# PSUM bank assignment and read-back semaphores for the embedding select and lookup-transpose stages

A Trainium2 kernel in raw Bass, reviewed for correctness before it was run.

## The reference

~~~python
import numpy as np
import jax
import jax.numpy as jnp
def _softmax(x, axis=-1):
    return jax.nn.softmax(x, axis=axis)
def _gelu(x):
    return jax.nn.gelu(x, approximate=True)
def _silu(x):
    return jax.nn.silu(x)
def _sigmoid(x):
    return jax.nn.sigmoid(x)
def _layernorm(x, axis=-1, eps=1e-05):
    m = jnp.mean(x, axis=axis, keepdims=True)
    v = jnp.var(x, axis=axis, keepdims=True)
    return (x - m) / jnp.sqrt(v + eps)
def _scatter_add(tgt, idx, src, axis=0):
    return tgt.at[idx].add(src)
def _segment_sum(src, seg, n):
    return jax.ops.segment_sum(src, seg, n)
kernel_name = 'mk_dlrm_tower_d1_rec_r8_754774'
def setup_inputs(seed: int=0):
    np.random.seed(seed)
    _w = jnp.asarray
    def _rec_inputs():
        import jax
        import jax.numpy as jnp
        _tk = jax.random.key(seed)
        dense_ctx = jax.random.normal(jax.random.fold_in(_tk, 190), (512, 16), jnp.float32)
        ids = jnp.stack([jax.random.randint(jax.random.fold_in(_tk, 200 + f), (512,), 0, v, jnp.int32) for f, v in enumerate([1250, 1000, 12500, 1250, 125000, 1000, 12500, 1000, 1000, 1250, 1000, 12500, 12500, 12500, 12500, 1250, 1000, 1000, 1250, 12500, 12500, 1250, 1250, 1250, 1250, 1000, 1250])], axis=1)
        tbl_0 = 0.05 * jax.random.normal(jax.random.fold_in(_tk, 500 + 0), (1250, 128), jnp.float32)
        tbl_1 = 0.05 * jax.random.normal(jax.random.fold_in(_tk, 500 + 1), (1000, 128), jnp.float32)
        tbl_2 = 0.05 * jax.random.normal(jax.random.fold_in(_tk, 500 + 2), (12500, 128), jnp.float32)
        tbl_3 = 0.05 * jax.random.normal(jax.random.fold_in(_tk, 500 + 3), (1250, 128), jnp.float32)
        tbl_4 = 0.05 * jax.random.normal(jax.random.fold_in(_tk, 500 + 4), (125000, 128), jnp.float32)
        tbl_5 = 0.05 * jax.random.normal(jax.random.fold_in(_tk, 500 + 5), (1000, 128), jnp.float32)
        tbl_6 = 0.05 * jax.random.normal(jax.random.fold_in(_tk, 500 + 6), (12500, 128), jnp.float32)
        tbl_7 = 0.05 * jax.random.normal(jax.random.fold_in(_tk, 500 + 7), (1000, 128), jnp.float32)
        tbl_8 = 0.05 * jax.random.normal(jax.random.fold_in(_tk, 500 + 8), (1000, 128), jnp.float32)
        tbl_9 = 0.05 * jax.random.normal(jax.random.fold_in(_tk, 500 + 9), (1250, 128), jnp.float32)
        tbl_10 = 0.05 * jax.random.normal(jax.random.fold_in(_tk, 500 + 10), (1000, 128), jnp.float32)
        tbl_11 = 0.05 * jax.random.normal(jax.random.fold_in(_tk, 500 + 11), (12500, 128), jnp.float32)
        tbl_12 = 0.05 * jax.random.normal(jax.random.fold_in(_tk, 500 + 12), (12500, 128), jnp.float32)
        tbl_13 = 0.05 * jax.random.normal(jax.random.fold_in(_tk, 500 + 13), (12500, 128), jnp.float32)
        tbl_14 = 0.05 * jax.random.normal(jax.random.fold_in(_tk, 500 + 14), (12500, 128), jnp.float32)
        tbl_15 = 0.05 * jax.random.normal(jax.random.fold_in(_tk, 500 + 15), (1250, 128), jnp.float32)
        tbl_16 = 0.05 * jax.random.normal(jax.random.fold_in(_tk, 500 + 16), (1000, 128), jnp.float32)
        tbl_17 = 0.05 * jax.random.normal(jax.random.fold_in(_tk, 500 + 17), (1000, 128), jnp.float32)
        tbl_18 = 0.05 * jax.random.normal(jax.random.fold_in(_tk, 500 + 18), (1250, 128), jnp.float32)
        tbl_19 = 0.05 * jax.random.normal(jax.random.fold_in(_tk, 500 + 19), (12500, 128), jnp.float32)
        tbl_20 = 0.05 * jax.random.normal(jax.random.fold_in(_tk, 500 + 20), (12500, 128), jnp.float32)
        tbl_21 = 0.05 * jax.random.normal(jax.random.fold_in(_tk, 500 + 21), (1250, 128), jnp.float32)
        tbl_22 = 0.05 * jax.random.normal(jax.random.fold_in(_tk, 500 + 22), (1250, 128), jnp.float32)
        tbl_23 = 0.05 * jax.random.normal(jax.random.fold_in(_tk, 500 + 23), (1250, 128), jnp.float32)
        tbl_24 = 0.05 * jax.random.normal(jax.random.fold_in(_tk, 500 + 24), (1250, 128), jnp.float32)
        tbl_25 = 0.05 * jax.random.normal(jax.random.fold_in(_tk, 500 + 25), (1000, 128), jnp.float32)
        tbl_26 = 0.05 * jax.random.normal(jax.random.fold_in(_tk, 500 + 26), (1250, 128), jnp.float32)
        _rk = jax.random.fold_in(_tk, 7)
        W_top1 = 0.0521996 * jax.random.normal(jax.random.fold_in(_tk, 801), (367, 512), jnp.float32)
        W_top2 = 0.0441942 * jax.random.normal(jax.random.fold_in(_tk, 802), (512, 256), jnp.float32)
        W_top3 = 0.0625 * jax.random.normal(jax.random.fold_in(_tk, 803), (256, 1), jnp.float32)
        b_top1 = jnp.zeros((512,), jnp.float32)
        b_top2 = jnp.zeros((256,), jnp.float32)
        return (dense_ctx, ids, tbl_0, tbl_1, tbl_2, tbl_3, tbl_4, tbl_5, tbl_6, tbl_7, tbl_8, tbl_9, tbl_10, tbl_11, tbl_12, tbl_13, tbl_14, tbl_15, tbl_16, tbl_17, tbl_18, tbl_19, tbl_20, tbl_21, tbl_22, tbl_23, tbl_24, tbl_25, tbl_26, W_top1, b_top1, W_top2, b_top2, W_top3)
    dense_ctx, ids, tbl_0, tbl_1, tbl_2, tbl_3, tbl_4, tbl_5, tbl_6, tbl_7, tbl_8, tbl_9, tbl_10, tbl_11, tbl_12, tbl_13, tbl_14, tbl_15, tbl_16, tbl_17, tbl_18, tbl_19, tbl_20, tbl_21, tbl_22, tbl_23, tbl_24, tbl_25, tbl_26, W_top1, b_top1, W_top2, b_top2, W_top3 = _rec_inputs()
    def _L0_rec_setup():
        import jax, jax.numpy as jnp
        import numpy as np
        def _tri_indices(num_feas):
            return np.array([i * num_feas + j for j in range(1, num_feas) for i in range(j)], dtype=np.int32)
        key = jax.random.key(seed)
        batch, num_feas, embed_dim = (2048, 27, 128)
        inputs = jax.random.normal(key, (batch, num_feas, embed_dim), dtype=jnp.float32)
        return {'inputs': inputs, 'num_feas': num_feas}
    _L0_rec_all = _L0_rec_setup()
    _L0_rec_in = {k: v for k, v in _L0_rec_all.items() if k in ()}
    del _L0_rec_all
    return {'dense_ctx': dense_ctx, 'ids': ids, 'tbl_0': tbl_0, 'tbl_1': tbl_1, 'tbl_2': tbl_2, 'tbl_3': tbl_3, 'tbl_4': tbl_4, 'tbl_5': tbl_5, 'tbl_6': tbl_6, 'tbl_7': tbl_7, 'tbl_8': tbl_8, 'tbl_9': tbl_9, 'tbl_10': tbl_10, 'tbl_11': tbl_11, 'tbl_12': tbl_12, 'tbl_13': tbl_13, 'tbl_14': tbl_14, 'tbl_15': tbl_15, 'tbl_16': tbl_16, 'tbl_17': tbl_17, 'tbl_18': tbl_18, 'tbl_19': tbl_19, 'tbl_20': tbl_20, 'tbl_21': tbl_21, 'tbl_22': tbl_22, 'tbl_23': tbl_23, 'tbl_24': tbl_24, 'tbl_25': tbl_25, 'tbl_26': tbl_26, 'W_top1': W_top1, 'b_top1': b_top1, 'W_top2': W_top2, 'b_top2': b_top2, 'W_top3': W_top3}
def reference(dense_ctx, ids, tbl_0, tbl_1, tbl_2, tbl_3, tbl_4, tbl_5, tbl_6, tbl_7, tbl_8, tbl_9, tbl_10, tbl_11, tbl_12, tbl_13, tbl_14, tbl_15, tbl_16, tbl_17, tbl_18, tbl_19, tbl_20, tbl_21, tbl_22, tbl_23, tbl_24, tbl_25, tbl_26, W_top1, b_top1, W_top2, b_top2, W_top3):
    import jax
    import jax.numpy as jnp
    def _L0_rec_ref(inputs, num_feas):
        import jax, jax.numpy as jnp
        import numpy as np
        def _tri_indices(num_feas):
            return np.array([i * num_feas + j for j in range(1, num_feas) for i in range(j)], dtype=np.int32)
        dot = jnp.einsum('bnd,bmd->bnm', inputs, inputs)
        idx = jnp.asarray(_tri_indices(num_feas))
        flat = dot.reshape(inputs.shape[0], num_feas * num_feas)
        return flat[:, idx]
    e = jnp.stack([tbl_0[ids[:, 0]], tbl_1[ids[:, 1]], tbl_2[ids[:, 2]], tbl_3[ids[:, 3]], tbl_4[ids[:, 4]], tbl_5[ids[:, 5]], tbl_6[ids[:, 6]], tbl_7[ids[:, 7]], tbl_8[ids[:, 8]], tbl_9[ids[:, 9]], tbl_10[ids[:, 10]], tbl_11[ids[:, 11]], tbl_12[ids[:, 12]], tbl_13[ids[:, 13]], tbl_14[ids[:, 14]], tbl_15[ids[:, 15]], tbl_16[ids[:, 16]], tbl_17[ids[:, 17]], tbl_18[ids[:, 18]], tbl_19[ids[:, 19]], tbl_20[ids[:, 20]], tbl_21[ids[:, 21]], tbl_22[ids[:, 22]], tbl_23[ids[:, 23]], tbl_24[ids[:, 24]], tbl_25[ids[:, 25]], tbl_26[ids[:, 26]]], axis=1)
    z = _L0_rec_ref(e, 27)
    z = z.reshape(z.shape[0], -1)
    h = jnp.concatenate([z, dense_ctx], axis=1)
    h = jnp.maximum(h @ W_top1 + b_top1, 0.0)
    h = jnp.maximum(h @ W_top2 + b_top2, 0.0)
    y = h @ W_top3
    return y
_drawn_inputs = setup_inputs
def setup_inputs(seed=0):
    import zlib
    import numpy as np
    out = dict(_drawn_inputs(seed))
    spreads = {'b_top1': (0.0, 0.1), 'b_top2': (0.0, 0.1)}
    factors = {}
    for name, (base, spread) in spreads.items():
        noise = np.random.default_rng([zlib.crc32(name.encode()), seed]).standard_normal(out[name].shape)
        drawn = base * np.exp(spread * noise) if base else spread * noise
        out[name] = jnp.asarray(drawn.astype(out[name].dtype))
    for name, factor in factors.items():
        out[name] = (out[name] * factor).astype(out[name].dtype)
    return out
~~~

## The kernel before

This version passed the check below.

~~~python
from contextlib import ExitStack
import concourse.bass as bass
import concourse.mybir as mybir
import numpy as np
FP32 = mybir.dt.float32
FP32R = mybir.dt.float32r
INT32 = mybir.dt.int32
ALU = mybir.AluOpType
ACT = mybir.ActivationFunctionType
P = 128
BATCH = 512
DIM = 128
ROWS = [1250, 1000, 12500, 1250, 125000, 1000, 12500, 1000, 1000, 1250, 1000, 12500, 12500, 12500,
        12500, 1250, 1000, 1000, 1250, 12500, 12500, 1250, 1250, 1250, 1250, 1000, 1250]
NF = len(ROWS)
DENSE = 16
H1, H2 = 512, 256
TILES = BATCH // P
CHUNK = 125
SELECTED = sorted(sorted(range(NF), key=lambda f: (ROWS[f], f))[:8], key=lambda f: (ROWS[f], f))
LOOKED_UP = [f for f in range(NF) if f not in SELECTED]
SLOTS = LOOKED_UP + SELECTED
NS, NL = len(SELECTED), len(LOOKED_UP)
CHUNKS = [ROWS[f] // CHUNK for f in SELECTED]
MAX_CHUNKS = max(CHUNKS)
FIRST_CHUNK = [sum(CHUNKS[:k]) for k in range(NS + 1)]
FIRST_ONEHOT = [FIRST_CHUNK[k] - k for k in range(NS + 1)]
CHUNK_OF = [FIRST_CHUNK[k] + c for k in range(NS) for c in range(CHUNKS[k] - 1)]
SIZES = sorted(set(CHUNKS))
PER_BANK = 4
LOOKUP_GROUPS = [list(range(g, min(g + PER_BANK, NL))) for g in range(0, NL, PER_BANK)]
NG = len(LOOKUP_GROUPS)
QUAD = 32
SIDE = P // QUAD
GROUPS = P // SIDE
STEP_GROUPS = 8
STEPS = GROUPS // STEP_GROUPS
WIDTH = 4
def pack_plan():
    copies, pairs = [], []
    blocks = range(1, NF, WIDTH)
    for b0 in blocks:
        rows = min(WIDTH, NF - b0)
        copies.append((b0 * QUAD, QUAD, rows, b0))
        pairs += [(a, b) for b in range(b0, b0 + rows) for a in range(b0)]
    for r in range(1, WIDTH):
        inner = [b0 for b0 in blocks if b0 + r < NF]
        copies.append(((1 + r) * QUAD + 1, WIDTH * (QUAD + 1), len(inner), r))
        pairs += [(b0 + x, b0 + r) for b0 in inner for x in range(r)]
    return copies, pairs
COPIES, PAIRS = pack_plan()
NPAIRS = NF * (NF - 1) // 2
FEATURES = NPAIRS + DENSE
K1 = -(-FEATURES // P)
K2, K3 = H1 // P, H2 // P
WRITTEN = [sum(count * width for _, _, count, width in COPIES[:n]) for n in range(len(COPIES) + 1)]
COPIES_OF = [min(n for n, w in enumerate(WRITTEN) if w >= min((k + 1) * P, NPAIRS)) for k in range(K1)]
ROOM = max(first + step * count for first, step, count, _ in COPIES)
WARM_UP = 10
LATE = 0
ONEHOT_RING = 10
TABLE_RING = 2
IDS_RING = 3
FEED_RING = 2
def feature_rows():
    at = []
    for a, b in PAIRS:
        i, j = sorted((SLOTS[a], SLOTS[b]))
        at.append(j * (j - 1) // 2 + i)
    return at + list(range(NPAIRS, FEATURES))
def schedule():
    lookups = [("transpose", t, g) for t in range(TILES) for g in range(NG)]
    order = []
    def add(*steps):
        for step in steps:
            if step[0] == "gram" and step[2] == 0:
                while lookups and lookups[0][1] <= step[1]:
                    order.append(lookups.pop(0))
            order.append(step)
    def add_lookups():
        order.append(lookups.pop(0))
    for k in range(NS):
        add(("select", k))
        if k >= LATE:
            add_lookups()
    for t in range(TILES):
        for c in range(STEPS):
            add(("gram", t, c))
            if lookups and lookups[0][1] <= t + 1:
                add_lookups()
            if t == TILES - 1:
                add(*[[("features", t - 1)], [("layer1", t - 1)], [], [("layer2", t - 1), ("layer3", t - 1)]][c])
            elif t:
                add(("features layer1 layer2 layer3".split()[c], t - 1))
    add(*[(stage, TILES - 1) for stage in ("features", "layer1", "layer2", "layer3")])
    return order
SCHEDULE = schedule()
FEED = {step: n for n, step in enumerate(s for s in SCHEDULE if s[0] in ("select", "transpose"))}
def tower(nc, dense, ids, ids_rows, tables, w1, b1, w2, b2, w3, out):
    with ExitStack() as ctx:
        def sb(name, shape, dt=FP32):
            return ctx.enter_context(nc.sbuf_tensor(name, shape, dt))
        def ps(name, shape):
            return ctx.enter_context(nc.psum_tensor(name, shape, FP32))
        def sem(name):
            return ctx.enter_context(nc.semaphore(name))
        ids_sb = sb("ids_sb", [P, TILES, NF], INT32)
        rows_sb = sb("rows_sb", [P, TILES, NL, DIM])
        ids_all = sb("ids_all", [CHUNK, IDS_RING, BATCH], INT32)
        raw = sb("raw", [CHUNK, TABLE_RING, MAX_CHUNKS * DIM])
        hi = sb("hi", [CHUNK, TABLE_RING, MAX_CHUNKS * DIM], FP32R)
        lo = sb("lo", [CHUNK, TABLE_RING, MAX_CHUNKS * DIM], FP32R)
        onehot = sb("onehot", [CHUNK, ONEHOT_RING, BATCH], FP32R)
        onehot_last = sb("onehot_last", [CHUNK, 2, BATCH], FP32R)
        distance = sb("distance", [CHUNK, BATCH])
        number_i = sb("number_i", [CHUNK, 2, MAX_CHUNKS], INT32)
        number = sb("number", [CHUNK, 2, MAX_CHUNKS])
        minus_last = sb("minus_last", [CHUNK, 2])
        embT = sb("embT", [P, TILES, GROUPS, SIDE, QUAD])
        identity = sb("identity", [P, P])
        blocks = sb("blocks", [P, GROUPS, NF])
        square = sb("square", [P, ROOM])
        feats = sb("feats", [P, 2, K1 * P])
        featsT = sb("featsT", [P, K1 * P])
        h1T = sb("h1T", [P, K2 * P])
        h2T = sb("h2T", [P, K3 * P])
        y_sb = sb("y_sb", [1, BATCH])
        w1_sb = sb("w1_sb", [P, K1, H1])
        w2_sb = sb("w2_sb", [P, K2, H2])
        w3_sb = sb("w3_sb", [P, K3])
        b1_sb = sb("b1_sb", [P, K2])
        b2_sb = sb("b2_sb", [P, K3])
        feed = ps("feed", [P, FEED_RING, BATCH])
        gram = ps("gram", [P, 2, 2, BATCH])
        mlp = ps("mlp", [P, 2, BATCH])
        ids_in = sem("ids_in")
        gathered = [[sem(f"gathered_{t}_{g}") for g in range(NG)] for t in range(TILES)]
        table_in = [sem(f"table_in_{r}") for r in range(TABLE_RING)]
        ids_all_in = [sem(f"ids_all_in_{r}") for r in range(IDS_RING)]
        w_in = sem("w_in")
        dense_in = [sem(f"dense_in_{t}") for t in range(2)]
        out_done = sem("out_done")
        setup = sem("setup")
        number_done = sem("number_done")
        pad_done = sem("pad_done")
        hi_done = sem("hi_done")
        lo_done = sem("lo_done")
        negated = sem("negated")
        onehot_done = sem("onehot_done")
        distance_done = sem("distance_done")
        last_done = sem("last_done")
        chunk_used = sem("chunk_used")
        transposed = sem("transposed")
        feed_read = sem("feed_read")
        gram_full = sem("gram_full")
        blocks_act = sem("blocks_act")
        blocks_dve = sem("blocks_dve")
        square_done = sem("square_done")
        packed = sem("packed")
        featsT_full = sem("featsT_full")
        featsT_done = sem("featsT_done")
        l1_full = sem("l1_full")
        h1_done = sem("h1_done")
        l2_full = sem("l2_full")
        h2_done = sem("h2_done")
        l3_full = sem("l3_full")
        y_done = sem("y_done")
        def block_in(n, q):
            rows = gram[q * QUAD:(q + 1) * QUAD, n % 2, :, 0:4 * SIDE * NF]
            return rows.rearrange("p b (g m) -> p b g m", g=4)[:, :, :, q * NF:(q + 1) * NF]
        def block_out(c, q):
            rows = blocks[q * QUAD:(q + 1) * QUAD, c * STEP_GROUPS:(c + 1) * STEP_GROUPS, :]
            return rows.rearrange("p (b g) f -> p b g f", b=2)
        block = ctx.enter_context(nc.Block())
        @block.sync
        def _(sp):
            sp.dma_start(ids_sb[:, :, :], ids.rearrange("(t p) f -> p t f", p=P)).then_inc(ids_in, 16)
            def load_selected(k):
                f, n = SELECTED[k], CHUNKS[k]
                if k >= IDS_RING:
                    sp.wait_ge(onehot_done, FIRST_ONEHOT[k - IDS_RING + 1])
                    sp.wait_ge(distance_done, k - IDS_RING + 1)
                sp.dma_start(ids_all[:, k % IDS_RING, :],
                             ids_rows[f:f + 1, :].broadcast_to([CHUNK, BATCH])).then_inc(ids_all_in[k % IDS_RING], 16)
                if k < TABLE_RING:
                    return
                sp.wait_ge(hi_done, k - TABLE_RING + 1)
                sp.wait_ge(lo_done, k - TABLE_RING + 1)
                sp.dma_start(raw[:, k % TABLE_RING, 0:n * DIM],
                             tables[f].rearrange("(p c) d -> p (c d)", c=n)).then_inc(table_in[k % TABLE_RING], 16)
            load_selected(0)
            load_selected(1)
            sp.dma_start(w1_sb[:, :, :], w1.rearrange("(k p) n -> p k n", p=P)).then_inc(w_in, 16)
            sp.dma_start(w2_sb[:, :, :], w2.rearrange("(k p) n -> p k n", p=P)).then_inc(w_in, 16)
            for dst, src in ((w3_sb, w3), (b1_sb, b1), (b2_sb, b2)):
                sp.dma_start(dst[:, :], src).then_inc(w_in, 16)
            def load_dense(t):
                if t >= 2:
                    sp.wait_ge(featsT_full, t - 1)
                sp.dma_start(feats[:, t % 2, NPAIRS:FEATURES], dense[t * P:(t + 1) * P, :]).then_inc(dense_in[t % 2], 16)
            load_dense(0)
            load_dense(1)
            for k in range(2, NS):
                load_selected(k)
            load_dense(2)
            load_dense(3)
            sp.wait_ge(y_done, TILES)
            sp.dma_start(out.rearrange("n o -> o n"), y_sb[:, :]).then_inc(out_done, 16)
            sp.wait_ge(out_done, 16)
        @block.gpsimd
        def _(pool):
            for n, chunks in enumerate(SIZES):
                pool.iota(number_i[:, n, 0:chunks], pattern=[[1, chunks]], base=0,
                          channel_multiplier=chunks).then_inc(setup, 1)
            pool.memset(identity[:, :], 0.0).then_inc(setup, 1)
            constants = len(SIZES) + 1
            pool.wait_ge(setup, constants)
            pool.affine_select(out=identity[:, :], in_=identity[:, :], compare_op=ALU.not_equal, fill=1.0,
                               base=0, pattern=[[-1, P]], channel_multiplier=1).then_inc(setup, 1)
            pool.wait_ge(ids_in, 16)
            for t in range(TILES):
                for g, group in enumerate(LOOKUP_GROUPS):
                    for n in group:
                        f = LOOKED_UP[n]
                        pool.indirect_dma_start(
                            rows_sb[:, t, n, :], None, tables[f],
                            bass.IndirectOffsetOnAxis(ap=ids_sb[:, t, f:f + 1], axis=0),
                        ).then_inc(gathered[t][g], 16)
        SETUP = len(SIZES) + 2
        @block.scalar
        def _(act):
            def split_hi(k):
                n, r = CHUNKS[k], k % TABLE_RING
                act.wait_ge(table_in[r], 16 * (k // TABLE_RING + 1))
                if k >= TABLE_RING:
                    act.wait_ge(chunk_used, FIRST_CHUNK[k - TABLE_RING + 1])
                    act.wait_ge(lo_done, k - TABLE_RING + 1)
                act.activation(hi[:, r, 0:n * DIM], raw[:, r, 0:n * DIM], ACT.Copy).then_inc(hi_done, 1)
            def read_feed(step):
                n = FEED[step]
                bank = feed[:, n % FEED_RING, :]
                if step[0] == "select":
                    act.wait_ge(chunk_used, FIRST_CHUNK[step[1] + 1])
                    act.activation(embT[:, :, :, :, NL + step[1]].rearrange("p t g s -> p t s g"),
                                   bank.rearrange("p (t s g) -> p t s g", t=TILES, s=SIDE),
                                   ACT.Copy).then_inc(feed_read, 1)
                else:
                    _, t, g = step
                    group = LOOKUP_GROUPS[g]
                    act.wait_ge(transposed, t * NG + g + 1)
                    act.activation(embT[:, t, :, :, group[0]:group[-1] + 1].rearrange("p g s f -> p f s g"),
                                   bank[:, 0:len(group) * P].rearrange("p (f s g) -> p f s g", s=SIDE, g=GROUPS),
                                   ACT.Copy).then_inc(feed_read, 1)
            for k in range(TABLE_RING):
                f, n = SELECTED[k], CHUNKS[k]
                act.dma_start(raw[:, k, 0:n * DIM], tables[f].rearrange("(p c) d -> p (c d)", c=n)).then_inc(table_in[k], 16)
            def select_last(k):
                act.wait_ge(ids_all_in[k % IDS_RING], 16 * (k // IDS_RING + 1))
                size = SIZES.index(CHUNKS[k])
                if k:
                    act.wait_ge(last_done, k)
                act.activation(distance[:, :], ids_all[:, k % IDS_RING, :], ACT.Abs,
                               bias=minus_last[:, size:size + 1]).then_inc(distance_done, 1)
                act.wait_ge(distance_done, k + 1)
                if k >= 2:
                    act.wait_ge(chunk_used, FIRST_CHUNK[k - 1])
                act.activation(onehot_last[:, k % 2, :], distance[:, :], ACT.Relu,
                               bias=1.0, scale=-1.0).then_inc(last_done, 1)
            act.wait_ge(number_done, len(SIZES))
            for n, chunks in enumerate(SIZES):
                act.activation(minus_last[:, n:n + 1], number[:, n, chunks - 1:chunks], ACT.Copy,
                               scale=-1.0).then_inc(negated, 1)
            split_hi(0)
            act.wait_ge(negated, len(SIZES))
            select_last(0)
            split_hi(1)
            for step in SCHEDULE:
                if step[0] == "select":
                    if step[1] + 1 < NS:
                        select_last(step[1] + 1)
                    read_feed(step)
                    if step[1] + 2 < NS:
                        split_hi(step[1] + 2)
                elif step[0] == "transpose":
                    read_feed(step)
                elif step[0] == "gram":
                    _, t, c = step
                    n = t * STEPS + c
                    act.wait_ge(gram_full, n + 1)
                    if t and c == 0:
                        act.wait_ge(square_done, t)
                    for q in range(SIDE // 2):
                        act.activation(block_out(c, q), block_in(n, q), ACT.Copy).then_inc(blocks_act, 1)
                elif step[0] == "layer1":
                    t = step[1]
                    act.wait_ge(w_in, 16 * 5)
                    if t:
                        act.wait_ge(l2_full, K3 * t)
                    for m in range(K2):
                        if m % 2 == 0:
                            act.wait_ge(l1_full, 2 * t + m // 2 + 1)
                        act.activation(h1T[:, m * P:(m + 1) * P], mlp[:, m // 2, (m % 2) * P:(m % 2 + 1) * P],
                                       ACT.Relu, bias=b1_sb[:, m:m + 1]).then_inc(h1_done, 1)
                elif step[0] == "layer2":
                    t = step[1]
                    if t:
                        act.wait_ge(l3_full, t)
                    for m in range(K3):
                        act.wait_ge(l2_full, K3 * t + m + 1)
                        act.activation(h2T[:, m * P:(m + 1) * P], mlp[:, m, 0:P], ACT.Relu,
                                       bias=b2_sb[:, m:m + 1]).then_inc(h2_done, 1)
        @block.vector
        def _(dve):
            dve.memset(embT[:, :, :, :, NF:QUAD].rearrange("p t g s f -> p (t g s) f"), 0.0).then_inc(pad_done, 1)
            dve.memset(feats[:, :, FEATURES:K1 * P], 0.0).then_inc(pad_done, 1)
            dve.wait_ge(setup, SETUP)
            for n, chunks in enumerate(SIZES):
                dve.tensor_copy(number[:, n, 0:chunks], number_i[:, n, 0:chunks]).then_inc(number_done, 1)
            def split_lo(k):
                n, r = CHUNKS[k], k % TABLE_RING
                dve.wait_ge(hi_done, k + 1)
                dve.tensor_tensor(lo[:, r, 0:n * DIM], raw[:, r, 0:n * DIM],
                                  hi[:, r, 0:n * DIM], ALU.subtract).then_inc(lo_done, 1)
            def select(k):
                size = SIZES.index(CHUNKS[k])
                dve.wait_ge(ids_all_in[k % IDS_RING], 16 * (k // IDS_RING + 1))
                for c in range(CHUNKS[k] - 1):
                    n = FIRST_ONEHOT[k] + c
                    if n >= ONEHOT_RING:
                        dve.wait_ge(chunk_used, CHUNK_OF[n - ONEHOT_RING] + 1)
                    dve.tensor_scalar(onehot[:, n % ONEHOT_RING, :], ids_all[:, k % IDS_RING, :],
                                      number[:, size, c:c + 1], None, ALU.is_equal).then_inc(onehot_done, 1)
            dve.wait_ge(number_done, len(SIZES))
            for step in SCHEDULE:
                if step[0] == "select":
                    select(step[1])
                    if step[1] == 0:
                        split_lo(0)
                    if step[1] + 1 < NS:
                        split_lo(step[1] + 1)
                elif step[0] == "gram":
                    _, t, c = step
                    n = t * STEPS + c
                    dve.wait_ge(gram_full, n + 1)
                    if t and c == 0:
                        dve.wait_ge(square_done, t)
                    for q in range(SIDE // 2, SIDE):
                        dve.tensor_copy(block_out(c, q), block_in(n, q)).then_inc(blocks_dve, 1)
                    if c < STEPS - 1:
                        continue
                    dve.wait_ge(blocks_act, 2 * STEPS * (t + 1))
                    dve.wait_ge(blocks_dve, 2 * STEPS * (t + 1))
                    if t:
                        dve.wait_ge(packed, len(COPIES) * t)
                    dve.transpose(square[:, 0:NF * QUAD].rearrange("p (j i) -> p j i", i=QUAD),
                                  blocks[:, :, :].rearrange("p g j -> p j g")).then_inc(square_done, 1)
                    dve.wait_ge(square_done, t + 1)
                    if t >= 2:
                        dve.wait_ge(featsT_full, t - 1)
                    at = 0
                    for first, pitch, count, width in COPIES:
                        src = square[:, first:first + pitch * count].rearrange("p (r x) -> p r x", x=pitch)
                        dst = feats[:, t % 2, at:at + count * width].rearrange("p (r x) -> p r x", x=width)
                        dve.tensor_copy(dst, src[:, :, 0:width]).then_inc(packed, 1)
                        at += count * width
                elif step[0] == "features":
                    t = step[1]
                    dve.wait_ge(featsT_full, t + 1)
                    if t:
                        dve.wait_ge(l1_full, 2 * t)
                    dve.tensor_copy(featsT[:, :], mlp[:, 0, 0:K1 * P]).then_inc(featsT_done, 1)
                elif step[0] == "layer3":
                    t = step[1]
                    dve.wait_ge(l3_full, t + 1)
                    dve.tensor_copy(y_sb[:, t * P:(t + 1) * P], mlp[0:1, 0, 0:P]).then_inc(y_done, 1)
        @block.tensor
        def _(pe):
            pe.wait_ge(setup, SETUP)
            for _ in range(WARM_UP):
                pe.matmul(mlp[:, 1, 0:P], identity[:, :], identity[:, :], start=True, stop=True)
            for step in SCHEDULE:
                kind, t = step[0], step[1]
                if step in FEED:
                    n = FEED[step]
                    if n >= FEED_RING:
                        pe.wait_ge(feed_read, n - FEED_RING + 1)
                    bank = feed[:, n % FEED_RING, :]
                if kind == "select":
                    k = t
                    r = k % TABLE_RING
                    n = CHUNKS[k]
                    pe.wait_ge(hi_done, k + 1)
                    def moving(c):
                        if c == n - 1:
                            pe.wait_ge(last_done, k + 1)
                            return onehot_last[:, k % 2, :]
                        q = FIRST_ONEHOT[k] + c
                        pe.wait_ge(onehot_done, q + 1)
                        return onehot[:, q % ONEHOT_RING, :]
                    if k == 0:
                        for c in range(n):
                            pe.matmul(bank, hi[:, r, c * DIM:(c + 1) * DIM], moving(c), start=(c == 0), stop=False)
                        pe.wait_ge(lo_done, 1)
                        for c in range(n):
                            pe.matmul(bank, lo[:, r, c * DIM:(c + 1) * DIM], moving(c), start=False,
                                      stop=(c == n - 1)).then_inc(chunk_used, 1)
                        continue
                    pe.wait_ge(lo_done, k + 1)
                    for c in range(n):
                        ones = moving(c)
                        pe.matmul(bank, hi[:, r, c * DIM:(c + 1) * DIM], ones, start=(c == 0), stop=False)
                        pe.matmul(bank, lo[:, r, c * DIM:(c + 1) * DIM], ones, start=False,
                                  stop=(c == n - 1)).then_inc(chunk_used, 1)
                elif kind == "transpose":
                    g = step[2]
                    pe.wait_ge(gathered[t][g], 16 * len(LOOKUP_GROUPS[g]))
                    for x, m in enumerate(LOOKUP_GROUPS[g]):
                        last = pe.transpose(bank[:, x * P:(x + 1) * P], rows_sb[:, t, m, :], identity[:, :])
                    last.then_inc(transposed, 1)
                elif kind == "gram":
                    c = step[2]
                    n = t * STEPS + c
                    if c == 0:
                        pe.wait_ge(pad_done, 2)
                        pe.wait_ge(feed_read, 1 + max(m for s, m in FEED.items() if s[0] == "select" or s[1] == t))
                    if n >= 2:
                        pe.wait_ge(blocks_act, 2 * (n - 1))
                        pe.wait_ge(blocks_dve, 2 * (n - 1))
                    for g in range(STEP_GROUPS):
                        first = c * STEP_GROUPS + g
                        padded = embT[:, t, first, :, :].rearrange("p s f -> p (s f)")
                        four = embT[:, t, first, :, 0:NF]
                        last = pe.matmul(gram[:, n % 2, g // 4, (g % 4) * SIDE * NF:(g % 4 + 1) * SIDE * NF],
                                         padded, four, start=True, stop=True)
                    last.then_inc(gram_full, 1)
                elif kind == "features":
                    if t:
                        pe.wait_ge(y_done, t)
                    for k in range(K1):
                        if k == K1 - 1:
                            pe.wait_ge(dense_in[t % 2], 16 * (t // 2 + 1))
                        pe.wait_ge(packed, len(COPIES) * t + COPIES_OF[k])
                        last = pe.transpose(mlp[:, 0, k * P:(k + 1) * P], feats[:, t % 2, k * P:(k + 1) * P], identity[:, :])
                    last.then_inc(featsT_full, 1)
                elif kind == "layer1":
                    pe.wait_ge(w_in, 16 * 5)
                    pe.wait_ge(featsT_done, t + 1)
                    for m in range(K2):
                        for k in range(K1):
                            last = pe.matmul(mlp[:, m // 2, (m % 2) * P:(m % 2 + 1) * P], w1_sb[:, k, m * P:(m + 1) * P],
                                             featsT[:, k * P:(k + 1) * P], start=(k == 0), stop=(k == K1 - 1))
                        if m % 2:
                            last.then_inc(l1_full, 1)
                elif kind == "layer2":
                    for m in range(K3):
                        for k in range(K2):
                            pe.wait_ge(h1_done, K2 * t + max(k + 1, 2))
                            last = pe.matmul(mlp[:, m, 0:P], w2_sb[:, k, m * P:(m + 1) * P],
                                             h1T[:, k * P:(k + 1) * P], start=(k == 0), stop=(k == K2 - 1))
                        last.then_inc(l2_full, 1)
                elif kind == "layer3":
                    for k in range(K3):
                        pe.wait_ge(h2_done, K3 * t + k + 1)
                        last = pe.matmul(mlp[0:1, 0, 0:P], w3_sb[:, k:k + 1], h2T[:, k * P:(k + 1) * P],
                                         start=(k == 0), stop=(k == K3 - 1))
                    last.then_inc(l3_full, 1)
def kernel(**inputs):
    import concourse.bacc as bacc
    from concourse.bass_utils import run_bass_kernel_spmd
    def columns(v):
        return np.ascontiguousarray(np.asarray(v).reshape(-1, P).T)
    w1 = np.asarray(inputs["W_top1"])
    w1_rows = np.zeros((K1 * P, H1), w1.dtype)
    w1_rows[:FEATURES] = w1[feature_rows()]
    ids = np.ascontiguousarray(inputs["ids"])
    arrays = {
        "in_dense": np.ascontiguousarray(inputs["dense_ctx"]),
        "in_ids": ids,
        "in_ids_rows": np.ascontiguousarray(ids.T),
        **{f"in_tbl_{f}": np.ascontiguousarray(inputs[f"tbl_{f}"]) for f in range(NF)},
        "in_w1": w1_rows,
        "in_b1": columns(inputs["b_top1"]),
        "in_w2": np.ascontiguousarray(inputs["W_top2"]),
        "in_b2": columns(inputs["b_top2"]),
        "in_w3": columns(inputs["W_top3"]),
    }
    nc = bacc.Bacc("TRN2", target_bir_lowering=False, num_devices=1)
    dram = {name: nc.dram_tensor(name, a.shape, mybir.dt.from_np(a.dtype), kind="ExternalInput").ap()
            for name, a in arrays.items()}
    y = nc.dram_tensor("out_y", (BATCH, 1), FP32, kind="ExternalOutput").ap()
    tower(nc, dram["in_dense"], dram["in_ids"], dram["in_ids_rows"], [dram[f"in_tbl_{f}"] for f in range(NF)],
          dram["in_w1"], dram["in_b1"], dram["in_w2"], dram["in_b2"], dram["in_w3"], y)
    return run_bass_kernel_spmd(nc, [arrays], core_ids=[0]).results[0]["out_y"]
~~~

## The change

The shared two-bank `feed` ring, which served both the one-hot selects and the lookup transposes through one counter, is replaced by two separate double buffers. Selects now accumulate in the two `mlp` banks, which stand idle until the first `features` step, and transposes alternate over the two banks of `rowsT`. Each stream gets its own read-back counter, `selected_read` or `lookups_read`, so that select k+1 can start while ScalarE still evacuates select k. PSUM stays at eight banks.

~~~diff
--- before.py
+++ after.py
@@ -60,9 +60,8 @@
 LATE = 0
 ONEHOT_RING = 10
 TABLE_RING = 2
 IDS_RING = 3
-FEED_RING = 2
 def feature_rows():
     at = []
     for a, b in PAIRS:
         i, j = sorted((SLOTS[a], SLOTS[b]))
@@ -94,9 +93,8 @@
                 add(("features layer1 layer2 layer3".split()[c], t - 1))
     add(*[(stage, TILES - 1) for stage in ("features", "layer1", "layer2", "layer3")])
     return order
 SCHEDULE = schedule()
-FEED = {step: n for n, step in enumerate(s for s in SCHEDULE if s[0] in ("select", "transpose"))}
 def tower(nc, dense, ids, ids_rows, tables, w1, b1, w2, b2, w3, out):
     with ExitStack() as ctx:
         def sb(name, shape, dt=FP32):
             return ctx.enter_context(nc.sbuf_tensor(name, shape, dt))
@@ -129,9 +127,9 @@
         w2_sb = sb("w2_sb", [P, K2, H2])
         w3_sb = sb("w3_sb", [P, K3])
         b1_sb = sb("b1_sb", [P, K2])
         b2_sb = sb("b2_sb", [P, K3])
-        feed = ps("feed", [P, FEED_RING, BATCH])
+        rowsT = ps("rowsT", [P, 2, BATCH])
         gram = ps("gram", [P, 2, 2, BATCH])
         mlp = ps("mlp", [P, 2, BATCH])
         ids_in = sem("ids_in")
         gathered = [[sem(f"gathered_{t}_{g}") for g in range(NG)] for t in range(TILES)]
@@ -150,9 +148,10 @@
         distance_done = sem("distance_done")
         last_done = sem("last_done")
         chunk_used = sem("chunk_used")
         transposed = sem("transposed")
-        feed_read = sem("feed_read")
+        lookups_read = sem("lookups_read")
+        selected_read = sem("selected_read")
         gram_full = sem("gram_full")
         blocks_act = sem("blocks_act")
         blocks_dve = sem("blocks_dve")
         square_done = sem("square_done")
@@ -235,23 +234,20 @@
                 if k >= TABLE_RING:
                     act.wait_ge(chunk_used, FIRST_CHUNK[k - TABLE_RING + 1])
                     act.wait_ge(lo_done, k - TABLE_RING + 1)
                 act.activation(hi[:, r, 0:n * DIM], raw[:, r, 0:n * DIM], ACT.Copy).then_inc(hi_done, 1)
-            def read_feed(step):
-                n = FEED[step]
-                bank = feed[:, n % FEED_RING, :]
-                if step[0] == "select":
-                    act.wait_ge(chunk_used, FIRST_CHUNK[step[1] + 1])
-                    act.activation(embT[:, :, :, :, NL + step[1]].rearrange("p t g s -> p t s g"),
-                                   bank.rearrange("p (t s g) -> p t s g", t=TILES, s=SIDE),
-                                   ACT.Copy).then_inc(feed_read, 1)
-                else:
-                    _, t, g = step
-                    group = LOOKUP_GROUPS[g]
-                    act.wait_ge(transposed, t * NG + g + 1)
-                    act.activation(embT[:, t, :, :, group[0]:group[-1] + 1].rearrange("p g s f -> p f s g"),
-                                   bank[:, 0:len(group) * P].rearrange("p (f s g) -> p f s g", s=SIDE, g=GROUPS),
-                                   ACT.Copy).then_inc(feed_read, 1)
+            def read_selected(k):
+                act.wait_ge(chunk_used, FIRST_CHUNK[k + 1])
+                act.activation(embT[:, :, :, :, NL + k].rearrange("p t g s -> p t s g"),
+                               mlp[:, k % 2, :].rearrange("p (t s g) -> p t s g", t=TILES, s=SIDE),
+                               ACT.Copy).then_inc(selected_read, 1)
+            def read_lookups(t, g):
+                group = LOOKUP_GROUPS[g]
+                act.wait_ge(transposed, t * NG + g + 1)
+                act.activation(embT[:, t, :, :, group[0]:group[-1] + 1].rearrange("p g s f -> p f s g"),
+                               rowsT[:, (t * NG + g) % 2, 0:len(group) * P].rearrange(
+                                   "p (f s g) -> p f s g", s=SIDE, g=GROUPS),
+                               ACT.Copy).then_inc(lookups_read, 1)
             for k in range(TABLE_RING):
                 f, n = SELECTED[k], CHUNKS[k]
                 act.dma_start(raw[:, k, 0:n * DIM], tables[f].rearrange("(p c) d -> p (c d)", c=n)).then_inc(table_in[k], 16)
             def select_last(k):
@@ -277,13 +273,13 @@
             for step in SCHEDULE:
                 if step[0] == "select":
                     if step[1] + 1 < NS:
                         select_last(step[1] + 1)
-                    read_feed(step)
+                    read_selected(step[1])
                     if step[1] + 2 < NS:
                         split_hi(step[1] + 2)
                 elif step[0] == "transpose":
-                    read_feed(step)
+                    read_lookups(step[1], step[2])
                 elif step[0] == "gram":
                     _, t, c = step
                     n = t * STEPS + c
                     act.wait_ge(gram_full, n + 1)
@@ -379,17 +375,15 @@
             for _ in range(WARM_UP):
                 pe.matmul(mlp[:, 1, 0:P], identity[:, :], identity[:, :], start=True, stop=True)
             for step in SCHEDULE:
                 kind, t = step[0], step[1]
-                if step in FEED:
-                    n = FEED[step]
-                    if n >= FEED_RING:
-                        pe.wait_ge(feed_read, n - FEED_RING + 1)
-                    bank = feed[:, n % FEED_RING, :]
                 if kind == "select":
                     k = t
                     r = k % TABLE_RING
                     n = CHUNKS[k]
+                    bank = mlp[:, k % 2, :]
+                    if k >= 2:
+                        pe.wait_ge(selected_read, k - 1)
                     pe.wait_ge(hi_done, k + 1)
                     def moving(c):
                         if c == n - 1:
                             pe.wait_ge(last_done, k + 1)
@@ -413,17 +407,21 @@
                                   stop=(c == n - 1)).then_inc(chunk_used, 1)
                 elif kind == "transpose":
                     g = step[2]
                     pe.wait_ge(gathered[t][g], 16 * len(LOOKUP_GROUPS[g]))
+                    n = t * NG + g
+                    if n >= 2:
+                        pe.wait_ge(lookups_read, n - 1)
                     for x, m in enumerate(LOOKUP_GROUPS[g]):
-                        last = pe.transpose(bank[:, x * P:(x + 1) * P], rows_sb[:, t, m, :], identity[:, :])
+                        last = pe.transpose(rowsT[:, n % 2, x * P:(x + 1) * P], rows_sb[:, t, m, :], identity[:, :])
                     last.then_inc(transposed, 1)
                 elif kind == "gram":
                     c = step[2]
                     n = t * STEPS + c
                     if c == 0:
                         pe.wait_ge(pad_done, 2)
-                        pe.wait_ge(feed_read, 1 + max(m for s, m in FEED.items() if s[0] == "select" or s[1] == t))
+                        pe.wait_ge(selected_read, NS)
+                        pe.wait_ge(lookups_read, NG * (t + 1))
                     if n >= 2:
                         pe.wait_ge(blocks_act, 2 * (n - 1))
                         pe.wait_ge(blocks_dve, 2 * (n - 1))
                     for g in range(STEP_GROUPS):
~~~

## The check

The check is the build for the chip, then a run in the instruction-level simulator with its race detector on. The run must end, and the outputs must be finite and agree with the reference within bounds. The ways it can end:

A. it passes
B. a data race: two accesses to the same memory (SBUF, PSUM or DRAM) that nothing orders, a PSUM bank conflict among them
C. a semaphore race: a wait that different increments can meet, or an increment or clear that is not ordered with a wait and can change what the wait sees
D. deadlock or hang: instructions wait on each other for ever, whether the build finds the cycle, the simulator stops, or the run times out
E. NaN or inf turns up in an output or on the way
F. wrong values: finite, but they differ from the reference by more than the check allows
G. a read of memory that was never written or still holds another tile's data, or an access out of bounds
H. the build refuses the kernel: no space, an operand or instruction that the hardware rules do not allow, or a check of the builder such as low-precision accumulation
I. the chip stops the program with an error

## The review, before the run

The constants first. Exactly eight tables have 1000 rows, so `NS` = 8, `NL` = 19, every `CHUNKS[k]` is 8 and `FIRST_CHUNK[k]` = 8k. `LOOKUP_GROUPS` has sizes 4, 4, 4, 4, 3, so `NG` = 5 and there are 20 transpose steps. `SCHEDULE` alternates the eight selects with (0,0)…(0,4),(1,0)…(1,2), and the grams follow.

**`mlp` shared by selects and the tower (least trusted place).**
- Select k writes `mlp[:, k % 2, :]`, and ACT reads it in `read_selected(k)` after `chunk_used >= FIRST_CHUNK[k + 1]`. The last increment sits on the `stop` matmul, for k = 0 too, whose lo loop runs last.
- Reuse: PE waits `selected_read, k - 1`. The previous user of the bank is k-2, whose read is increment number k-1. k=2 waits 1 and k=7 waits 6. The count is exact.
- Hand-over: the first tower write is `features` of tile 0, placed after gram(1,0). Its t=0 branch has no wait of its own. PE has already passed gram(0,0), which waits `selected_read, NS` = 8. Reads of selects 6 and 7 are therefore finished before `features` touches bank 0 or `layer1` touches bank 1.
- The warm-up writes `mlp[:, 1, 0:P]` on PE, and select 1 overwrites that bank on PE. Matmuls complete in program order, and the ten warm-ups already overwrite each other the same way. Select 1 opens with `start=True` over all 512 columns, so no warm-up value survives.
- ACT reads one bank while PE fills the other. DVE does not read `mlp` until `featsT_full`. There is no bank collision.

**`rowsT`.** PE uses `n = t * NG + g`. Transposes are popped from `lookups` in that order, so n matches issue order, and ACT computes the same `(t * NG + g) % 2`. PE waits `lookups_read, n - 1` for n ≥ 2, which covers the read of n-2. ACT waits `transposed, t * NG + g + 1`, one increment per step. At most 4·128 = 512 columns fill one bank.

**`embT` before the grams.** The old wait was on the largest feed index among selects and tile t's transposes. The new pair is `selected_read, NS` and `lookups_read, NG * (t + 1)`, giving 5, 10, 15, 20. `schedule()` drains every lookup with tile ≤ t before gram(t,0), so ACT reaches those reads first. Later lookup copies go to other tiles of `embT`.

**Orderings the old ring gave by accident.** Previously PE could not start select k before ACT had read select k-1. Every buffer that could depend on this has its own wait:
- `hi`: `chunk_used, FIRST_CHUNK[k - TABLE_RING + 1]` and `lo_done`.
- `lo`: DVE waits `hi_done, k + 1`, which follows ACT's `chunk_used` wait for k-2.
- `onehot`: `CHUNK_OF[n - ONEHOT_RING] + 1`.
- `onehot_last`: `chunk_used, FIRST_CHUNK[k - 1]`.
- `raw` and `ids_all`: SP waits on `hi_done`/`lo_done` and `onehot_done`/`distance_done`.

**Deadlock.** Select k needs `split_hi(k)` from ACT's step k-2, `select_last(k)` from step k-1 before its `read_selected`, and `split_lo(k)` from DVE's step k-1. These depend only on earlier selects and transposes on PE. Transpose n needs ACT's read n-2, which follows only earlier schedule steps. There is no cycle.

**Semaphores.** `selected_read` (final 8) and `lookups_read` (final 20) are each incremented only by ACT, in order. The semaphore total rises by one to under 60.

**Build.** `rowsT` 2 + `gram` 4 + `mlp` 2 = 8 banks, as before. The rearrange gives 4·4·32 = 512. No use of `feed`, `FEED`, `FEED_RING` or `feed_read` remains. `moving` closes over `n`, but is called only inside its own select step, so the later reassignment is harmless.

**Numerics.** The hi/lo products, their order and the fp32 accumulation are unchanged; only the destination bank moves. Every column read was written.

Chances: A 94%, B 2%, C 1%, D 1%, E 0.3%, F 0.7%, G 0.3%, H 0.5%, I 0.2%.

Forecast: A.

## The result

The version passed the check.

## An earlier try

An earlier version of this change deadlocked:

~~~text
DeadlockException: Deadlock detected!
simulate(): machine quiescent with 16 timeline(s) still parked — deadlock:
  core 0 I-1537: parked on SemWait { wait: SyncWait { sync_type: semaphore, id: 96, ant_name: Some("barrier_Pool_Activation_PE_DVE_SP_gather"), wait_mode: sem_ge_imm, wait_value: Some(4), wait_reg: None }, receive_overhead_ns: 8 }
  core 0 I-345: parked on SemWait { wait: SyncWait { sync_type: semaphore, id: 121, ant_name: Some("table_in_0"), wait_mode: sem_ge_imm, wait_value: Some(16), wait_reg: None }, receive_overhead_ns: 8 }
  core 0 I-347: parked on DeviceAcquire { device: Engine { engine: Activation, component: WAIT_STAGE }, role: OTHER, parts: DeviceParts { mask: 65535, mode: 0 } }
  core 0 I-591: parked on SemWait { wait: SyncWait { sync_type: semaphore, id: 133, ant_name: Some("hi_done"), wait_mode: sem_ge_imm, wait_value: Some(1), wait_reg: None }, receive_overhead_ns: 7 }
  core 0 I-593: parked on DeviceAcquire { device: Engine { engine: DVE, component: WAIT_STAGE }, role: OTHER, parts: DeviceParts { mask: 65535, mode: 0 } }
[cut]
~~~

From that version to this one:

~~~diff
--- before.py
+++ after.py
@@ -247,6 +247,9 @@
                                rowsT[:, (t * NG + g) % 2, 0:len(group) * P].rearrange(
                                    "p (f s g) -> p f s g", s=SIDE, g=GROUPS),
                                ACT.Copy).then_inc(lookups_read, 1)
+            for k in range(TABLE_RING):
+                f, n = SELECTED[k], CHUNKS[k]
+                act.dma_start(raw[:, k, 0:n * DIM], tables[f].rearrange("(p c) d -> p (c d)", c=n)).then_inc(table_in[k], 16)
             def select_last(k):
                 act.wait_ge(ids_all_in[k % IDS_RING], 16 * (k // IDS_RING + 1))
                 size = SIZES.index(CHUNKS[k])
~~~

## Why

The version holds because each bank pair has its own read-back counter and each table slot its own load semaphore, and each reuse wait covers the previous user of that bank or slot.

**`mlp` during the selects.** Select k writes `mlp[:, k % 2, :]`. Before that PE runs `pe.wait_ge(selected_read, k - 1)` for k ≥ 2. Read k-2 is increment number k-1, so select 2 waits for 1 and select 7 for 6. The wait `pe.wait_ge(hi_done, k + 1)` that follows bears on the same order, because ScalarE issues `split_hi(k)` after `read_selected(k - 2)`; a version with a smaller `selected_read` count was not run.

**`mlp` handed to the tower.** The first `features` step has no wait on the selects of its own; its `if t:` skips tile 0. The earlier gram(0,0) on PE has `pe.wait_ge(selected_read, NS)`, which is 8, so reads 6 and 7 are done by then. That same line also guards `embT`. Without it gram(0,0) could read columns 25 and 26, those of selects 6 and 7, before ScalarE had written them (not run); the earlier ones are covered by select 7's wait for 6.

**`rowsT`.** PE and ScalarE both derive the bank from `t * NG + g`. `lookups` is popped in that order, so the number equals the issue order. `pe.wait_ge(lookups_read, n - 1)` covers read n-2. For the grams, `lookups_read, NG * (t + 1)` gives 5, 10, 15 and 20. At gram(0,0) eight transposes have been issued and only the first five are needed. The wait is enough.

**`raw`.** The earlier try decides this place. SP's `load_selected` returns at `if k < TABLE_RING:` before it reaches the table DMA, so SP loads tables only for k = 2 to 7. The first two tables come from ScalarE's own loop, `act.dma_start(raw[:, k, 0:n * DIM], ...).then_inc(table_in[k], 16)`. The earlier version lacked those lines, and nothing else could start the chain:
- ScalarE's `split_hi(0)` waits `table_in[r]` for 16 with r = 0. The report shows a wait parked on `table_in_0` for 16.
- That wait stands before `act.activation(hi[...])...then_inc(hi_done, 1)`, so `hi_done` stays 0. A second line shows a wait on `hi_done` for 1. In the code, DVE's `split_lo(0)`, PE's select 0 and SP's load of table 2 all ask for that value.
- SP's first load into slot 0 is for k = 2, behind `sp.wait_ge(hi_done, k - TABLE_RING + 1)`, which is 1. That load cannot rescue the first wait.

With the loop restored the counts close. `table_in[0]` gets 16 from ScalarE and 16 each from SP for k = 2, 4 and 6; the waits are 16, 32, 48 and 64. SP issues k = 2 only after `hi_done` reaches 1, which follows the arrival of table 0. So two loads are never in flight on one of these semaphores.

**Numbers.** The hi and lo products and their order are unchanged. Each accumulation opens with `start=(c == 0)` over all 512 columns, so the warm-up values in bank 1 do not survive.

**Not settled.** The pass covers the run as a whole, with the race detector on. No run removes a single PSUM wait, so which of them is strictly needed is read from the code. No timing is shown, so any gain from overlapping select k+1 with the read of select k is open.

## On a chip

The Trainium skill's PSUM page says that two engines on the same bank and quadrant at once raise an error on the chip, even at disjoint columns. On `mlp` and `rowsT` the waits in the code, not the simulator's timing, keep the engines apart, and on `gram` ScalarE and VectorE read different quadrants; a run on a chip, and its rounding of the FP32R products, is not shown.

## The review in hindsight

The forecast was right. The deciding steps were the exact reuse counts for both bank pairs ("k=2 waits 1 and k=7 waits 6") and the hand-over argument, which saw that `features` of tile 0 has no wait of its own on the selects (it does wait on `packed` and `dense_in`, which the review passes over) and traced the order back to `selected_read, NS` at gram(0,0).

There is one real gap. For `raw` the review says only "SP waits on `hi_done`/`lo_done`", which covers the refills for k ≥ 2. The deadlock paragraph begins at `split_hi(k)` and assumes that the table arrives. `table_in` was never counted. The increments for k = 0 and 1 come only from the three-line ScalarE loop directly below the rewritten `read_lookups`, and the earlier try hung when that loop was missing. In this version the loop stands, so the conclusion is unaffected. Finding SP's `if k < TABLE_RING:` and its early return, then looking for the other producer, would have closed the point.

## What to carry to other kernels

When helpers are replaced in one engine's block, count the producers of every semaphore that the block still waits on, including the first trips: a ring's first fill may be issued by a different engine from its refills, and losing it stops every engine downstream. When a shared ring is split into separate buffers, redo each reuse wait with real numbers, and find the wait that covers the hand-over to the bank's next owner, which may stand in an earlier step than the first write.
